# A change to a kernel

A Trainium2 kernel in raw Bass. Each change is traced through the code before it is run; then its result is given, and at the end why.

## The inputs

From the reference program:

~~~python
kernel_name = 'mk_gnn_resnorm_d2_gnn_r32_525ce9'
~~~

The reference program's inputs, by name, type and shape:

~~~text
x: float32 [50000, 64]
src: int32 [50000]
dst: int32 [50000]
edge_attr_32: float32 [50000, 32]
edge_weight: float32 [50000]
L0_gnn_W: float32 [64, 64]
L0_gnn_b: float32 [64]
L1_gnn_W_emb: float32 [32, 64]
L1_gnn_b_emb: float32 [64]
L1_gnn_Wl: float32 [3, 64, 64]
L1_gnn_bl: float32 [3, 64]
L1_gnn_Wr: float32 [3, 64, 64]
L1_gnn_br: float32 [3, 64]
L1_gnn_We: float32 [3, 64, 64]
L1_gnn_att: float32 [3, 64]
L1_gnn_bias: float32 [3, 64]
~~~

## The kernel

This version passes the check below. Parts that the changes do not touch are left out, as marked.

~~~python
from contextlib import ExitStack
import numpy as np
import concourse.bass as bass
from concourse import mybir
F32 = mybir.dt.float32
BF16 = mybir.dt.bfloat16
I32 = mybir.dt.int32
I16 = mybir.dt.int16
ALU = mybir.AluOpType
ACT = mybir.ActivationFunctionType
AX = mybir.AxisListType.X
ds = bass.ds
P = 128
N = 50000
E = 50000
C = 64
R = 32
GAT = 3
LAYERS = 1 + GAT
CH = 16
NCH = -(-E // (P * CH))
ET = NCH * CH
NT = ET
ROWS = ET * P
NTR = -(-N // P)
STEPS = 7
PAIRS = 2 * STEPS
ROUNDS = -(-(ET + NTR - 1) // PAIRS)
K = ROUNDS * PAIRS
W = 68
WGT, LAST, MAXI = C, C + 1, C + 2
SELP = 100
SELQ = ET // SELP
QUAD = 4
QCH = CH // QUAD
UNITS = NT // QUAD
BIG = 1e30
FAR = 1 << 17
SLOPE = 0.2
EPS = 1e-5
PROJ = 3 * C
def w(eng, sem, value):
    if not isinstance(value, int) or value > 0:
        eng.wait_ge(sem, value)
def waits_apart(eng, reached, *waits):
    known = [(sem, v if isinstance(v, int) else eng.to_reg(v)) for sem, v in waits]
    eng.wait_ge(reached, 1)
    for sem, v in known:
        if not isinstance(v, int) or v > 0:
            eng.wait_ge(sem, v)
def chunk_loop(eng, body, layer):
    peeled = 1 if layer == 0 else 0
    body(0, 0)
    for it in range(peeled):
        for k in range(1, 5):
            body(it, k)
    with eng.Fori(peeled, (NCH - 1) // 4) as it:
        for k in range(1, 5):
            body(it, k)
def unit_loop(eng, stages):
    def turn(four, r):
        for s, stage in enumerate(stages):
            if stage is None:
                continue
            if isinstance(four, int) and not 0 <= 4 * four + r - s < UNITS:
                continue
            stage(4 * four + (r - s), (r - s) % 4, four + (r - s) // 4 + 1)
    peeled = -(-(len(stages) - 1) // 4)
    for x in range(peeled):
        for r in range(4):
            turn(x, r)
    with eng.Fori(peeled, UNITS // 4) as it:
        for r in range(4):
            turn(it, r)
    for r in range(len(stages) - 1):
        turn(UNITS // 4, r)
def build(nc, io):
    ctx = ExitStack()
    with ctx:
        def sb(name, shape, dt=F32):
            return ctx.enter_context(nc.sbuf_tensor(name, shape, dt))
        def sem(name):
            return ctx.enter_context(nc.semaphore(name))
        def dram(name, shape, dt=F32):
            return nc.dram_tensor(name, shape, dt, kind="Internal").ap()
        xl_tab = [dram(f"xl_tab{i}", (ROWS, C)) for i in range(2)]
        xr_tab = [dram(f"xr_tab{i}", (ROWS, C)) for i in range(2)]
        x1_tab = dram("x1_tab", (ROWS, C))
        def unit_rows(tab, u):
            return tab.rearrange("(t p) c -> p t c", p=P)[:, ds(QUAD * u, QUAD), :]
        nodes = sb("nodes", [P, NT, W])
# ... lines 92 to 105 left out
        hot = [sb(f"hot{i}", [P, STEPS, P]) for i in range(2)]
        ident = sb("ident", [P, P])
# ... lines 108 to 110 left out
        zeros_b = sb("zeros_b", [1, 512], BF16)
        we = sb("we", [R + 1, GAT, C])
        pw = sb("pw", [C + 1, GAT, PROJ])
        w0 = sb("w0", [C + 1, C])
        att_b = sb("att_b", [P, GAT, C])
        bias_c = sb("bias_c", [C, GAT])
        bias_b = sb("bias_b", [P, C])
# ... lines 118 to 120 left out
        c_self = sb("c_self", [P, NT])
# ... lines 122 to 133 left out
        leaky = sb("leaky", [P, 2, QUAD, C])
        weighted = sb("weighted", [P, 2, QUAD, C])
        stat = sb("stat", [P, 4, 4, QUAD])
        region = sb("region", [P, 8192])
        def part(at, n, shape, rows=P):
            v = region[0:rows, at:at + n]
            names = " ".join("abcd"[:len(shape)])
            return v.rearrange(f"p ({names}) -> p {names}", **dict(zip("abcd", shape)))
# ... lines 142 to 145 left out
        t_self = part(1024, 1024, (4, QUAD, C))
        loaded = part(2048, 1024, (4, QUAD, C))
        projected = part(3072, 3072, (4, QUAD, PROJ))
        h_t = part(6144, 2048, (4, 512), C + 1)
        bank = [ctx.enter_context(nc.psum_tensor(f"bank{i}", [P, 512], F32)) for i in range(8)]
        z_ps = bank[0:2]
        tr_ps = bank[2]
        row_ps = bank[3]
        win_ps = bank[4:6]
        carry_ps = bank[6]
        ht_ps = bank[0:2]
        y_ps = bank[2:4]
        pj_ps = bank[4:8]
        loads = sem("loads")
        consts = sem("consts")
# ... lines 161 to 179 left out
        HALF = E // 8
# ... lines 181 to 202 left out
        before = temp((SELQ, K), BF16, SELP)
        pick = temp((SELQ, K), F32, SELP)
# ... lines 205 to 213 left out
        fold = temp((R,))
# ... lines 215 to 218 left out
        HK = K // 2
        N_LOADS = 28
# ... lines 221 to 250 left out
        res_in = [sem(f"res_in{i}") for i in range(4)]
        row_out = [sem(f"row_out{i}") for i in range(4)]
        norm_out = [sem(f"norm_out{i}") for i in range(4)]
        copy_done = sem("copy_done")
        f_t = sem("f_t")
        f_t_copied = sem("f_t_copied")
        y_done = sem("y_done")
        mean_sum = sem("mean_sum")
        mean_done = sem("mean_done")
        center_done = sem("center_done")
        square_done = sem("square_done")
# ... lines 262 to 264 left out
        norm_done = sem("norm_done")
# ... lines 266 to 270 left out
        h_done = sem("h_done")
        h_t_done = sem("h_t_done")
        h_t_copied = sem("h_t_copied")
        proj_done = sem("proj_done")
# ... lines 275 to 278 left out
        res_added = sem("res_added")
        EVEN = [(NCH + 1) // 2, NCH // 2]
        def gath_target(layer, it, k, q):
            kk = k + NCH * layer
            uses = 2 * it + kk // 2 + 1
            if layer == 0:
                return uses * 16 * QUAD
            return 16 * QUAD * EVEN[kk % 2] + (uses - EVEN[kk % 2]) * 32 * QUAD
        block = ctx.enter_context(nc.Block())
        @block.sync
        def _(sp):
            def load(to, frm):
                sp.dma_start(to, frm).then_inc(loads, 16)
            load(last_i, io["tile_last"])
            load(rows_i[:, 0], io["row_dst"].rearrange("(q p) l -> p q l", p=SELP))
# ... lines 294 to 306 left out
            load(pw[0:C, :, C:2 * C], io["Wr"].rearrange("l k c -> k l c"))
            load(pw[C:C + 1, :, 0:C], io["bl"][None])
            load(pw[C:C + 1, :, C:2 * C], io["br"][None])
            load(w0[0:C, :], io["W0"])
            load(w0[C:C + 1, :], io["b0"][None])
            load(att_b[:, :, :], io["att"][None].to_broadcast([P, GAT, C]))
            load(bias_c[:, :], io["bias_t"])
            load(bias_b[:, :], io["bias"][GAT - 1:GAT, :].to_broadcast([P, C]))
            def edge_phase(layer):
                def idx(it, k):
                    kk = k + NCH * layer
                    w(sp, msg_done, 4 * it + kk - 3)
                    sp.dma_start(edge_idx[:, kk % 4], io["edge_idx"][ds(4 * it + k, 1)].rearrange(
                        "o p a t -> (o p) a t")).then_inc(idx_in[kk % 4], 16)
                def body(it, k):
                    idx(it, k)
                    if layer == 0:
                        return
                    for q in range(QCH):
                        n = 4 * (4 * it + k + NCH * (layer - 1)) + q
                        w(sp, z_done, n - 3)
                        sp.dma_start(attr[:, q, :], io["attr_t"][:, ds((4 * it + k) * CH * P + q * 512, 512)]
                                     ).then_inc(attr_in[q], 16)
                if layer:
                    for s in range(4):
                        sp.wait_ge(row_out[s], PER_LAYER * layer)
                        sp.wait_ge(norm_out[s], PER_LAYER // 2)
                    sp.wait_ge(s_score, UNITS * layer)
                chunk_loop(sp, body, layer)
            def node_phase(layer):
                n0 = UNITS * layer
                cur = (layer - 1) % 2
                nxt = layer % 2
                def fetch(u, s, n):
                    if layer == 0:
                        w(sp, y_done, u - 3)
                        sp.dma_start(loaded[:, s], unit_rows(io["x"], u)).then_inc(row_in[s], 16)
                    else:
                        w(sp, self_part, UNITS * (layer - 1) + u - 3)
                        sp.dma_start(loaded[:, s], unit_rows(xl_tab[cur], u)).then_inc(row_in[s], 16)
                    if layer == GAT:
                        w(sp, res_added, 2 * (u - 3))
                        sp.dma_start(projected[:, s, :, 0:C], unit_rows(x1_tab, u)).then_inc(res_in[s], 16)
                def store_norm(u, s, n):
                    sp.wait_ge(norm_done, (0 if layer == 0 else UNITS) + u + 1)
                    to = x1_tab if layer == 0 else io["out"]
                    sp.dma_start(unit_rows(to, u), h[:, s]).then_inc(norm_out[s], 16)
                def store_proj(u, s, n):
                    sp.wait_ge(proj_copied, 2 * (n0 + u + 1))
                    sp.dma_start(unit_rows(xl_tab[nxt], u), projected[:, s, :, 0:C]).then_inc(row_out[s], 16)
                    sp.dma_start(unit_rows(xr_tab[nxt], u), projected[:, s, :, C:2 * C]).then_inc(row_out[s], 16)
                sp.wait_ge(add_done[1], ROUNDS * (layer + 1) + 1)
                if layer == 0:
                    unit_loop(sp, [fetch, None, None, store_norm, None, store_proj])
                elif layer < GAT:
                    unit_loop(sp, [fetch, None, store_proj])
                else:
                    unit_loop(sp, [fetch, None, None, store_norm])
            for layer in range(LAYERS):
                edge_phase(layer)
                node_phase(layer)
            for s in range(4):
                sp.wait_ge(norm_out[s], PER_LAYER)
        @block.gpsimd
        def _(pool):
            g = nc.gpsimd
            g.memset(ident[:, :], 0.0).then_inc(consts, 1)
            g.memset(zeros_b[:, :], 0.0).then_inc(consts, 1)
            g.memset(zero_row[:, :], 0.0).then_inc(consts, 1)
            g.memset(ones_b, 1.0).then_inc(consts, 1)
            g.memset(mean_c, 0.0).then_inc(consts, 1)
            g.iota(iota_i, pattern=[[1, P]], base=0, channel_multiplier=0).then_inc(consts, 1)
            g.iota(pid_i, pattern=[[0, 1]], base=0, channel_multiplier=1).then_inc(consts, 1)
            g.iota(tile_i, pattern=[[SELP, SELQ]], base=0, channel_multiplier=1).then_inc(consts, 1)
            g.iota(chunk_k, pattern=[[CH, NCH]], base=CH, channel_multiplier=0).then_inc(consts, 1)
            g.iota(round_i, pattern=[[0, NCH], [PAIRS, ROUNDS]], base=PAIRS,
                   channel_multiplier=0).then_inc(consts, 1)
            g.iota(k_i, pattern=[[1, K]], base=0, channel_multiplier=0).then_inc(consts, 1)
            pool.wait_ge(consts, 11)
            g.affine_select(out=ident[:, :], in_=ident[:, :], compare_op=ALU.not_equal, fill=1.0,
# ... lines 387 to 390 left out
            def edge_phase(layer):
                table = io["x"] if layer == 0 else xl_tab[(layer - 1) % 2]
                def body(it, k):
                    kk = k + NCH * layer
                    waits_apart(pool, consts, (idx_in[kk % 4], 16 * (it + kk // 4 + 1)),
                                (msg_done, 4 * it + kk - 1))
                    for t in range(CH):
                        q = (kk % 2) * QCH + t // QUAD
                        pool.indirect_dma_start(
                            gathered[:, kk % 2, t, :], None, table,
                            bass.IndirectOffsetOnAxis(edge_idx[:, kk % 4, 0, t:t + 1], 0),
                        ).then_inc(gat_in[q], 16)
                        if layer:
                            pool.indirect_dma_start(
                                gathered_r[:, kk % 2, t, :], None, xr_tab[(layer - 1) % 2],
                                bass.IndirectOffsetOnAxis(edge_idx[:, kk % 4, 1, t:t + 1], 0),
                            ).then_inc(gat_in[q], 16)
                if layer:
                    for s in range(4):
                        pool.wait_ge(row_out[s], PER_LAYER * layer)
                        pool.wait_ge(norm_out[s], PER_LAYER // 2)
                    pool.wait_ge(s_score, UNITS * layer)
                chunk_loop(pool, body, layer)
            def node_phase(layer):
                n0 = UNITS * (layer - 1)
                def clear(u, s, n):
                    if layer == 0:
                        pool.wait_ge(copy_done, u + 1)
                    else:
                        pool.wait_ge(edge_part, n0 + u + 1)
                    g.tensor_copy(nodes[:, ds(QUAD * u, QUAD), :],
                                  zero_row[:, None, :].to_broadcast([P, QUAD, W])).then_inc(cleared, 1)
                def self_share(u, s, n):
                    pool.wait_ge(row_in[s], 16 * ((UNITS // 4) * layer + n))
                    w(pool, h_done, n0 + u - 3)
                    g.tensor_tensor(t_self[:, s], loaded[:, s],
                                    c_self[:, ds(QUAD * u, QUAD)][:, :, None].to_broadcast([P, QUAD, C]),
                                    ALU.mult).then_inc(self_part, 1)
                if layer == 0:
                    unit_loop(pool, [None, clear, None, None, None, None])
                else:
                    pool.wait_ge(coef_v, 10 * layer)
                    unit_loop(pool, [self_share, clear if layer < GAT else None,
                                     None] + [None] * (layer == GAT))
            for layer in range(LAYERS):
                edge_phase(layer)
                node_phase(layer)
        @block.tensor
        def _(pe):
            mm, tr = nc.tensor.matmul, nc.tensor.transpose
            pe.wait_ge(prep_v, PV["before"])
            for half in range(2):
                for q in range(SELQ):
                    last = mm(bank[half][:, 0:HK], ones_b[:, :], before[:, q, half * HK:(half + 1) * HK],
                              start=q == 0, stop=q == SELQ - 1)
            last.then_inc(prep_t, 1)
            pe.wait_ge(prep_v, PV["pick"])
            for half in range(2):
                for q in range(SELQ):
                    last = mm(bank[2 + half][:, 0:HK], drow[:, q, :], pick[:, q, half * HK:(half + 1) * HK],
                              start=q == 0, stop=q == SELQ - 1)
            last.then_inc(prep_t, 1)
            pe.wait_ge(prep_v, PV["fold"])
            mm(bank[4][0:R, 0:1], fold, attr_sum, start=True, stop=True)
            for n in range(GAT):
# ... lines 456 to 493 left out
            def edge_phase(layer):
                def scores(it, k):
# ... lines 496 to 517 left out
                    tr(row_ps[0:1, 0:CH], scan_f[:, P - 1:P], ident[0:CH, 0:CH])
                    tr(row_ps[0:1, CH:2 * CH], scan_b[:, 0:1], ident[0:CH, 0:CH]).then_inc(ends_t, 1)
                    waits_apart(pe, consts, (rows_done, 3 * (n1 + 1)))
                    tr(row_ps[0:CH, 32:33], fwd_row[:, kk % 2, 0:CH], ident[0:1, 0:1])
                    tr(row_ps[0:CH, 33:34], bwd_row[:, 1:CH + 1], ident[0:1, 0:1]).then_inc(rows_t, 1)
                    waits_apart(pe, consts, (max_done, n1 + 1))
                    tr(row_ps[:, 64:64 + CH], seg_max[:, :], ident[0:CH, 0:CH]).then_inc(max_t, 1)
                def body(it, k):
                    if layer:
                        scores(it, k)
                    if not (isinstance(it, int) and k == 0):
                        rounds(layer, 4 * it + k - 1)
                    carry(layer, it, k)
                if layer:
                    pe.wait_ge(proj_copied, 2 * UNITS * layer)
                chunk_loop(pe, body, layer)
                rounds(layer, NCH - 1)
            def node_phase(layer):
                n0 = UNITS * layer
                def f_transpose(u, s, n):
                    waits_apart(pe, consts, (copy_done, u + 1), (f_t_copied, u - 1), (h_t_copied, u - 3))
                    for t in range(QUAD):
                        last = tr(ht_ps[s % 2][0:C, t * P:(t + 1) * P], h[:, s, t, :], ident[:, :])
                    last.then_inc(f_t, 1)
                def y(u, s, n):
                    pe.wait_ge(f_t_copied, u + 1)
                    pe.wait_ge(row_in[s], 16 * n)
                    w(pe, center_done, u - 1)
                    mm(y_ps[s % 2][:, 0:QUAD * C], ident[:, :], loaded[:, s].rearrange("p a b -> p (a b)"),
                       start=True, stop=True, skip_group_check=True)
                    for t in range(QUAD):
                        last = mm(y_ps[s % 2][:, t * C:(t + 1) * C], h_t[:, s, t * P:(t + 1) * P], w0[:, :],
                                  start=False, stop=True, skip_group_check=True)
                    last.then_inc(y_done, 1)
                def h_transpose(u, s, n):
                    if layer == 0:
                        other = min(u + 3, UNITS) if isinstance(u, int) else u + 3
                        waits_apart(pe, consts, (norm_done, u + 1), (f_t_copied, other), (h_t_copied, u - 1))
                    else:
                        waits_apart(pe, consts, (h_done, n0 - UNITS + u + 1), (h_t_copied, n0 + u - 1))
                    for t in range(QUAD):
                        last = tr(ht_ps[s % 2][0:C, t * P:(t + 1) * P], h[:, s, t, :], ident[:, :])
                    last.then_inc(h_t_done, 1)
                def project(u, s, n):
                    pe.wait_ge(h_t_copied, n0 + u + 1)
                    w(pe, proj_copied, 2 * (n0 + u - 1))
                    for t in range(QUAD):
                        last = mm(pj_ps[2 * (s % 2) + t // 2][:, t % 2 * PROJ:(t % 2 + 1) * PROJ],
                                  h_t[:, s, t * P:(t + 1) * P], pw[:, layer, :],
                                  start=t % 2 == 0, stop=t % 2 == 1, skip_group_check=True)
                    last.then_inc(proj_done, 1)
                pe.wait_ge(add_done[1], ROUNDS * (layer + 1) + 1)
                if layer == 0:
                    unit_loop(pe, [f_transpose, y, None, h_transpose, project, None])
                elif layer < GAT:
                    unit_loop(pe, [h_transpose, project, None])
            for layer in range(LAYERS):
                edge_phase(layer)
                node_phase(layer)
        @block.scalar
        def _(act):
            a = nc.scalar.activation
            act.wait_ge(prep_v, PV["all"])
            def edge_phase(layer):
                def body(it, k):
                    kk = k + NCH * layer
                    n = 4 * it + kk
                    n1 = n - NCH
                    ring = (k % 4) * CH
                    if layer:
                        for q in range(QCH):
                            nq = 4 * n1 + q
                            act.wait_ge(z_done, nq + 1)
                            w(act, leaky_done, nq - 1)
                            a(relu_z[:, q % 2], z_ps[q % 2][:, 0:QUAD * C].rearrange("p (t c) -> p t c", t=QUAD),
                              ACT.Relu, scale=1.0 - SLOPE).then_inc(relu_done, 1)
                        act.wait_ge(arg_done, n1 + 1)
                        w(act, carried, 4 * it + k - 1 + (NCH - 1) * layer)
                        a(rescale[:, :], neg_arg[:, :], ACT.Exp, scale=-1.0).then_inc(rescale_done, 1)
                        act.wait_ge(less_done, n1 + 1)
                        w(act, carry_done, n - 1)
                        a(msg[:, ring:ring + CH, WGT], less_max[:, :], ACT.Exp).then_inc(exp_done, 1)
                        act.wait_ge(exp_done, n1 + 1)
                        for t in range(CH):
                            last = a(msg[:, ring + t, 0:C], gathered[:, kk % 2, t, :], ACT.Copy,
                                     scale=msg[:, ring + t, WGT:WGT + 1])
                    else:
                        w(act, carry_done, n - 1)
                        for t in range(CH):
                            if t % QUAD == 0:
                                act.wait_ge(gat_in[kk % 2 * QCH + t // QUAD],
                                            gath_target(0, it, k, t // QUAD))
                            last = a(msg[:, ring + t, 0:C], gathered[:, kk % 2, t, :], ACT.Copy,
                                     scale=weight[:, ds((4 * it + k) * CH + t, 1)])
                    last.then_inc(msg_done, 1)
                if layer:
                    act.wait_ge(win_done[1], ROUNDS * layer + 1)
                chunk_loop(act, body, layer)
            def node_phase(layer):
                n0 = UNITS * layer
                ln0 = 0 if layer == 0 else UNITS
                def copy_sums(u, s, n):
                    w(act, h_t_done, u - 3)
                    w(act, norm_out[s], 16 * (n - 1))
                    a(h[:, s], nodes[:, ds(QUAD * u, QUAD), 0:C], ACT.Copy).then_inc(copy_done, 1)
                def f_copy(u, s, n):
                    act.wait_ge(f_t, u + 1)
                    w(act, proj_done, u - 3)
                    a(h_t[0:C, s, :], ht_ps[s % 2][0:C, :], ACT.Copy).then_inc(f_t_copied, 1)
                def square(u, s, n):
                    act.wait_ge(center_done, ln0 + u + 1)
                    w(act, var_done, ln0 + u - 1)
                    a(leaky[:, s % 2], h[:, s], ACT.Square).then_inc(square_done, 1)
                    act.wait_ge(var_done, ln0 + u + 1)
                    a(stat[:, s, 2], stat[:, s, 1], ACT.Sqrt, bias=eps_c[:, 0:1], scale=1.0 / C).then_inc(dev_done, 1)
                def h_copy(u, s, n):
                    act.wait_ge(h_t_done, n0 + u + 1)
                    w(act, proj_done, n0 + u - 3)
                    if layer:
                        a(h_t[0:C, s, :], ht_ps[s % 2][0:C, :], ACT.Relu,
                          bias=bias_c[:, layer - 1:layer]).then_inc(h_t_copied, 1)
                    else:
                        act.wait_ge(y_done, u + 1)
                        a(h_t[0:C, s, :], ht_ps[s % 2][0:C, :], ACT.Copy).then_inc(h_t_copied, 1)
                def proj_copy(u, s, n):
                    act.wait_ge(proj_done, n0 + u + 1)
                    w(act, s_leaky, n0 + u - 3)
                    w(act, row_out[s], PER_LAYER * layer + 32 * (n - 1))
                    for b in range(2):
                        a(projected[:, s, 2 * b:2 * b + 2, :],
                          pj_ps[2 * (s % 2) + b][:, 0:2 * PROJ].rearrange("p (t c) -> p t c", t=2),
                          ACT.Copy).then_inc(proj_copied, 1)
                if layer:
                    act.wait_ge(coef_v, 10 * (layer - 1) + 4)
                    a(c_edge[:, :], c_edge[:, :], ACT.Exp).then_inc(coef_a, 1)
                    a(c_self[:, :], c_self[:, :], ACT.Exp).then_inc(coef_a, 1)
                else:
                    act.wait_ge(add_done[1], ROUNDS + 1)
                    act.wait_ge(msg_done, NCH)
                if layer == 0:
                    unit_loop(act, [copy_sums, f_copy, square, h_copy, proj_copy, None])
                elif layer < GAT:
                    unit_loop(act, [h_copy, proj_copy, None])
                else:
                    unit_loop(act, [None, square, None, None])
            for layer in range(LAYERS):
                edge_phase(layer)
                node_phase(layer)
        @block.vector
        def _(dve):
            v = nc.vector
            step = [0]
            def seq(ins):
                step[0] += 1
                ins.then_inc(prep_v, 1)
                dve.wait_ge(prep_v, step[0])
            dve.wait_ge(loads, 16 * N_LOADS)
            dve.wait_ge(consts, 13)
            seq(v.tensor_copy(iota_f[:, :], iota_i))
            seq(v.tensor_copy(part_id[:, :], pid_i))
# ... lines 678 to 755 left out
            seq(v.memset(h_t[C:C + 1, :, :], 1.0))
            seq(v.memset(bwd_row[:, :], -BIG))
            seq(v.memset(eps_c[:, :], EPS))
            for s in (*hot_done, *win_done, *add_done):
                v.memset(less_max[:, 0:1], 0.0).then_inc(s, 1)
                dve.wait_ge(s, 1)
            seq(v.memset(spare, 0.0))
# ... lines 763 to 877 left out
            def node_phase(layer):
# ... lines 879 to 881 left out
                def coefficients():
                    base = [10 * (layer - 1)]
                    def cs(ins):
                        base[0] += 1
                        ins.then_inc(coef_v, 1)
                        dve.wait_ge(coef_v, base[0])
                    t1 = hot[0][:, :, :].rearrange("p a b -> p (a b)")[:, 0:NT]
                    t2 = hot[1][:, :, :].rearrange("p a b -> p (a b)")[:, 0:NT]
                    dve.wait_ge(add_done[0], ROUNDS * (layer + 1) + 1)
                    dve.wait_ge(add_done[1], ROUNDS * (layer + 1) + 1)
                    cs(v.tensor_scalar(t1, nodes[:, :, LAST], BIG, BIG, ALU.mult, ALU.subtract))
                    cs(v.tensor_tensor(t1, t1, nodes[:, :, MAXI], ALU.add))
                    cs(v.tensor_tensor(t2, t1, self_score[:, :], ALU.max))
                    v.tensor_tensor(c_edge[:, :], t1, t2, ALU.subtract)
                    cs(v.tensor_tensor(c_self[:, :], self_score[:, :], t2, ALU.subtract))
                    dve.wait_ge(coef_a, 2 * layer)
                    cs(v.tensor_tensor(t1, c_edge[:, :], nodes[:, :, WGT], ALU.mult))
                    cs(v.tensor_tensor(t1, t1, c_self[:, :], ALU.add))
                    cs(v.tensor_scalar(t1, t1, 1e-16, None, ALU.add))
                    cs(v.reciprocal(t2, t1))
                    cs(v.tensor_tensor(c_edge[:, :], c_edge[:, :], t2, ALU.mult))
                    cs(v.tensor_tensor(c_self[:, :], c_self[:, :], t2, ALU.mult))
                def new_rows(u, s, n):
                    if layer < GAT:
                        w(dve, h_t_done, n0 + u - 3)
                    else:
                        w(dve, norm_out[s], PER_LAYER // 2 + 16 * (n - 1))
                    q = ds(QUAD * u, QUAD)
                    v.tensor_tensor(h[:, s], nodes[:, q, 0:C],
                                    c_edge[:, q][:, :, None].to_broadcast([P, QUAD, C]),
                                    ALU.mult).then_inc(edge_part, 1)
                    dve.wait_ge(edge_part, nn + u + 1)
                    dve.wait_ge(self_part, nn + u + 1)
                    v.tensor_tensor(h[:, s], h[:, s], t_self[:, s], ALU.add).then_inc(h_done, 1)
                def norm_center(u, s, y):
                    w(dve, norm_done, ln0 + u - 3)
                    v.tensor_reduce(stat[:, s, 0], y, AX, ALU.add).then_inc(mean_sum, 1)
                    dve.wait_ge(mean_sum, ln0 + u + 1)
                    v.tensor_scalar(stat[:, s, 3], stat[:, s, 0], -1.0 / C, None, ALU.mult).then_inc(mean_done, 1)
                    dve.wait_ge(mean_done, ln0 + u + 1)
                    v.tensor_tensor(h[:, s], y, stat[:, s, 3][:, :, None].to_broadcast([P, QUAD, C]),
                                    ALU.add).then_inc(center_done, 1)
                def center0(u, s, n):
                    dve.wait_ge(y_done, u + 1)
                    dve.wait_ge(f_t, u + 1)
                    norm_center(u, s, y_ps[s % 2][:, 0:QUAD * C].rearrange("p (t c) -> p t c", t=QUAD))
                def center3(u, s, n):
                    dve.wait_ge(h_done, nn + u + 1)
                    v.tensor_tensor(h[:, s], h[:, s], bias_b[:, None, :].to_broadcast([P, QUAD, C]),
                                    ALU.add).then_inc(res_added, 1)
                    dve.wait_ge(res_added, 2 * u + 1)
                    dve.wait_ge(res_in[s], 16 * n)
                    v.tensor_tensor(h[:, s], h[:, s], projected[:, s, :, 0:C], ALU.add).then_inc(res_added, 1)
                    dve.wait_ge(res_added, 2 * u + 2)
                    norm_center(u, s, h[:, s])
                def scale(u, s, n):
                    dve.wait_ge(square_done, ln0 + u + 1)
                    v.tensor_reduce(stat[:, s, 1], leaky[:, s % 2], AX, ALU.add).then_inc(var_done, 1)
                    dve.wait_ge(dev_done, ln0 + u + 1)
                    v.reciprocal(stat[:, s, 3], stat[:, s, 2]).then_inc(inv_done, 1)
                    dve.wait_ge(inv_done, ln0 + u + 1)
                    v.tensor_tensor(h[:, s], h[:, s], stat[:, s, 3][:, :, None].to_broadcast([P, QUAD, C]),
                                    ALU.mult).then_inc(norm_done, 1)
                def self_scores(u, s, n):
                    dve.wait_ge(proj_copied, 2 * (n0 + u + 1))
                    w(dve, s_att, n0 + u - 1)
                    z = projected[:, s, :, 2 * C:]
                    v.scalar_tensor_tensor(out=relu_z[:, s % 2], in0=z, scalar=SLOPE, in1=z, op0=ALU.mult,
                                           op1=ALU.max).then_inc(s_leaky, 1)
                    dve.wait_ge(s_leaky, n0 + u + 1)
                    w(dve, s_score, n0 + u - 1)
                    v.tensor_tensor(weighted[:, s % 2], relu_z[:, s % 2],
                                    att_b[:, layer:layer + 1, :].to_broadcast([P, QUAD, C]),
                                    ALU.mult).then_inc(s_att, 1)
                    dve.wait_ge(s_att, n0 + u + 1)
                    v.tensor_reduce(self_score[:, ds(QUAD * u, QUAD)], weighted[:, s % 2], AX,
                                    ALU.add).then_inc(s_score, 1)
                if layer == 0:
                    unit_loop(dve, [None, center0, scale, None, None, self_scores])
                elif layer < GAT:
                    coefficients()
                    unit_loop(dve, [new_rows, None, self_scores])
                else:
                    coefficients()
                    unit_loop(dve, [new_rows, center3, scale, None])
            for layer in range(LAYERS):
                edge_phase(layer)
                node_phase(layer)
PER_LAYER = 32 * (UNITS // 4)
PE = mybir.EngineType.PE
DVE = mybir.EngineType.DVE
PV = {"before": 12, "pick": 23, "fold": 31, "we": 33, "all": 71}
def kernel(**inputs):
    import concourse.bacc as bacc
    from concourse.bass_utils import run_bass_kernel_spmd
    a = {k: np.ascontiguousarray(v) for k, v in inputs.items()}
    pad = ROWS - E
    def padded(v, fill):
        return np.pad(v, [(0, pad)] + [(0, 0)] * (v.ndim - 1), constant_values=fill)
    def columns(v):
        return np.ascontiguousarray(v.reshape(ET, P).T)
    dst, src = padded(a["dst"], FAR), padded(a["src"], 0)
    dst_g = padded(a["dst"], 0)
    after = np.concatenate([dst[1:], [-1]]).astype(np.int32)
# ... lines 986 to 990 left out
    ins = {
        "x": padded(a["x"], 0),
        "edge_idx": np.ascontiguousarray(
            np.stack([src, dst_g]).reshape(2, NCH, CH, P).transpose(1, 3, 0, 2)),
        "tile_last": np.ascontiguousarray(dst[P - 1::P].reshape(SELQ, SELP).T),
        "row_dst": dst.reshape(ET, P), "row_clast": c_last.reshape(ET, P), "row_cnext": c_next.reshape(ET, P),
# ... lines 997 to 1008 left out
    io = {k: nc.dram_tensor(f"in_{k}", v.shape, mybir.dt.from_np(v.dtype), kind="ExternalInput").ap()
          for k, v in ins.items()}
    io["out"] = nc.dram_tensor("out_x", (ROWS, C), F32, kind="ExternalOutput").ap()
# ... lines 1012 to 1015 left out
~~~

## The check

Each version is built for the chip and then run in the instruction-level simulator with its race detector on. The run must end, and the outputs must be finite and agree with the reference within bounds. A version can fail by a data race, a semaphore race, a deadlock, NaN or inf, wrong values, a read of memory that it has not written, or a refusal by the build. The simulator fills memory that was never written with NaN and refuses most reads of bytes that still belong to an earlier tile.

## Change 1, to the kernel above

~~~diff
--- before.py
+++ after.py
@@ -38,6 +38,7 @@
 FAR = 1 << 17
 SLOPE = 0.2
 EPS = 1e-5
+Y = 96
 PROJ = 3 * C
 def w(eng, sem, value):
     if not isinstance(value, int) or value > 0:
@@ -59,21 +60,20 @@
             body(it, k)
 def unit_loop(eng, stages):
     def turn(four, r):
-        for s, stage in enumerate(stages):
-            if stage is None:
+        for lag, stage in stages:
+            if isinstance(four, int) and not 0 <= 4 * four + r - lag < UNITS:
                 continue
-            if isinstance(four, int) and not 0 <= 4 * four + r - s < UNITS:
-                continue
-            stage(4 * four + (r - s), (r - s) % 4, four + (r - s) // 4 + 1)
-    peeled = -(-(len(stages) - 1) // 4)
+            stage(4 * four + (r - lag), (r - lag) % 4, four + (r - lag) // 4 + 1)
+    lags = max(lag for lag, _ in stages)
+    peeled = -(-lags // 4) + 1
     for x in range(peeled):
         for r in range(4):
             turn(x, r)
     with eng.Fori(peeled, UNITS // 4) as it:
         for r in range(4):
             turn(it, r)
-    for r in range(len(stages) - 1):
-        turn(UNITS // 4, r)
+    for r in range(lags):
+        turn(UNITS // 4 + r // 4, r % 4)
 def build(nc, io):
     ctx = ExitStack()
     with ctx:
@@ -111,7 +111,7 @@
         zeros_b = sb("zeros_b", [1, 512], BF16)
         we = sb("we", [R + 1, GAT, C])
         pw = sb("pw", [C + 1, GAT, PROJ])
-        w0 = sb("w0", [C + 1, C])
+        w0 = sb("w0", [C + 1, Y])
         att_b = sb("att_b", [P, GAT, C])
         bias_c = sb("bias_c", [C, GAT])
         bias_b = sb("bias_b", [P, C])
@@ -147,6 +147,10 @@
         loaded = part(2048, 1024, (4, QUAD, C))
         projected = part(3072, 3072, (4, QUAD, PROJ))
         h_t = part(6144, 2048, (4, 512), C + 1)
+        sums = hot[0][:, 0:4, :].rearrange("p a (b c) -> p (a b) c", c=C).rearrange(
+            "p (s t) c -> p s t c", s=2)
+        centered = [t_self, part(6144, 1024, (4, QUAD, C))]
+        normed = [h, part(7168, 1024, (4, QUAD, C))]
         bank = [ctx.enter_context(nc.psum_tensor(f"bank{i}", [P, 512], F32)) for i in range(8)]
         z_ps = bank[0:2]
         tr_ps = bank[2]
@@ -307,8 +311,8 @@
             load(pw[0:C, :, C:2 * C], io["Wr"].rearrange("l k c -> k l c"))
             load(pw[C:C + 1, :, 0:C], io["bl"][None])
             load(pw[C:C + 1, :, C:2 * C], io["br"][None])
-            load(w0[0:C, :], io["W0"])
-            load(w0[C:C + 1, :], io["b0"][None])
+            load(w0[0:C, 0:C], io["W0"])
+            load(w0[C:C + 1, 0:C], io["b0"][None])
             load(att_b[:, :, :], io["att"][None].to_broadcast([P, GAT, C]))
             load(bias_c[:, :], io["bias_t"])
             load(bias_b[:, :], io["bias"][GAT - 1:GAT, :].to_broadcast([P, C]))
@@ -345,23 +349,22 @@
                         w(sp, self_part, UNITS * (layer - 1) + u - 3)
                         sp.dma_start(loaded[:, s], unit_rows(xl_tab[cur], u)).then_inc(row_in[s], 16)
                     if layer == GAT:
-                        w(sp, res_added, 2 * (u - 3))
                         sp.dma_start(projected[:, s, :, 0:C], unit_rows(x1_tab, u)).then_inc(res_in[s], 16)
                 def store_norm(u, s, n):
                     sp.wait_ge(norm_done, (0 if layer == 0 else UNITS) + u + 1)
                     to = x1_tab if layer == 0 else io["out"]
-                    sp.dma_start(unit_rows(to, u), h[:, s]).then_inc(norm_out[s], 16)
+                    sp.dma_start(unit_rows(to, u), normed[layer // GAT][:, s]).then_inc(norm_out[s], 16)
                 def store_proj(u, s, n):
                     sp.wait_ge(proj_copied, 2 * (n0 + u + 1))
                     sp.dma_start(unit_rows(xl_tab[nxt], u), projected[:, s, :, 0:C]).then_inc(row_out[s], 16)
                     sp.dma_start(unit_rows(xr_tab[nxt], u), projected[:, s, :, C:2 * C]).then_inc(row_out[s], 16)
                 sp.wait_ge(add_done[1], ROUNDS * (layer + 1) + 1)
                 if layer == 0:
-                    unit_loop(sp, [fetch, None, None, store_norm, None, store_proj])
+                    unit_loop(sp, [(0, fetch), (9, store_norm), (13, store_proj)])
                 elif layer < GAT:
-                    unit_loop(sp, [fetch, None, store_proj])
+                    unit_loop(sp, [(0, fetch), (8, store_proj)])
                 else:
-                    unit_loop(sp, [fetch, None, None, store_norm])
+                    unit_loop(sp, [(0, fetch), (9, store_norm)])
             for layer in range(LAYERS):
                 edge_phase(layer)
                 node_phase(layer)
@@ -423,15 +426,24 @@
                 def self_share(u, s, n):
                     pool.wait_ge(row_in[s], 16 * ((UNITS // 4) * layer + n))
                     w(pool, h_done, n0 + u - 3)
-                    g.tensor_tensor(t_self[:, s], loaded[:, s],
-                                    c_self[:, ds(QUAD * u, QUAD)][:, :, None].to_broadcast([P, QUAD, C]),
-                                    ALU.mult).then_inc(self_part, 1)
+                    ins = g.tensor_tensor(t_self[:, s], loaded[:, s],
+                                          c_self[:, ds(QUAD * u, QUAD)][:, :, None].to_broadcast([P, QUAD, C]),
+                                          ALU.mult)
+                    if layer < GAT:
+                        ins.then_inc(self_part, 1)
+                        return
+                    ins.then_inc(res_added, 1)
+                    res = projected[:, s, :, 0:C]
+                    pool.wait_ge(res_in[s], 16 * n)
+                    g.tensor_tensor(res, res, bias_b[:, None, :].to_broadcast([P, QUAD, C]),
+                                    ALU.add).then_inc(res_added, 1)
+                    pool.wait_ge(res_added, 2 * (u + 1))
+                    g.tensor_tensor(t_self[:, s], t_self[:, s], res, ALU.add).then_inc(self_part, 1)
                 if layer == 0:
-                    unit_loop(pool, [None, clear, None, None, None, None])
+                    unit_loop(pool, [(1, clear)])
                 else:
                     pool.wait_ge(coef_v, 10 * layer)
-                    unit_loop(pool, [self_share, clear if layer < GAT else None,
-                                     None] + [None] * (layer == GAT))
+                    unit_loop(pool, [(2, self_share)] + ([(3, clear)] if layer < GAT else []))
             for layer in range(LAYERS):
                 edge_phase(layer)
                 node_phase(layer)
@@ -535,42 +547,42 @@
             def node_phase(layer):
                 n0 = UNITS * layer
                 def f_transpose(u, s, n):
-                    waits_apart(pe, consts, (copy_done, u + 1), (f_t_copied, u - 1), (h_t_copied, u - 3))
+                    waits_apart(pe, consts, (copy_done, u + 1), (f_t_copied, u))
                     for t in range(QUAD):
-                        last = tr(ht_ps[s % 2][0:C, t * P:(t + 1) * P], h[:, s, t, :], ident[:, :])
+                        last = tr(ht_ps[0][0:C, t * P:(t + 1) * P], sums[:, s % 2, t, :], ident[:, :])
                     last.then_inc(f_t, 1)
                 def y(u, s, n):
                     pe.wait_ge(f_t_copied, u + 1)
                     pe.wait_ge(row_in[s], 16 * n)
                     w(pe, center_done, u - 1)
-                    mm(y_ps[s % 2][:, 0:QUAD * C], ident[:, :], loaded[:, s].rearrange("p a b -> p (a b)"),
-                       start=True, stop=True, skip_group_check=True)
                     for t in range(QUAD):
-                        last = mm(y_ps[s % 2][:, t * C:(t + 1) * C], h_t[:, s, t * P:(t + 1) * P], w0[:, :],
-                                  start=False, stop=True, skip_group_check=True)
-                    last.then_inc(y_done, 1)
+                        mm(y_ps[s % 2][:, t * Y:(t + 1) * Y], h_t[:, s % 2, t * P:(t + 1) * P], w0[:, :],
+                           start=t == 0, stop=True, skip_group_check=True)
+                    mm(y_ps[s % 2][:, 0:QUAD * Y].rearrange("p (t c) -> p t c", t=QUAD)[:, :, 0:C],
+                       ident[:, :], loaded[:, s], start=False, stop=True,
+                       skip_group_check=True).then_inc(y_done, 1)
                 def h_transpose(u, s, n):
                     if layer == 0:
-                        other = min(u + 3, UNITS) if isinstance(u, int) else u + 3
-                        waits_apart(pe, consts, (norm_done, u + 1), (f_t_copied, other), (h_t_copied, u - 1))
+                        waits_apart(pe, consts, (norm_done, u + 1), (h_t_copied, u))
                     else:
                         waits_apart(pe, consts, (h_done, n0 - UNITS + u + 1), (h_t_copied, n0 + u - 1))
                     for t in range(QUAD):
-                        last = tr(ht_ps[s % 2][0:C, t * P:(t + 1) * P], h[:, s, t, :], ident[:, :])
+                        last = tr(ht_ps[1 if layer == 0 else s % 2][0:C, t * P:(t + 1) * P], h[:, s, t, :],
+                                  ident[:, :])
                     last.then_inc(h_t_done, 1)
                 def project(u, s, n):
                     pe.wait_ge(h_t_copied, n0 + u + 1)
                     w(pe, proj_copied, 2 * (n0 + u - 1))
                     for t in range(QUAD):
                         last = mm(pj_ps[2 * (s % 2) + t // 2][:, t % 2 * PROJ:(t % 2 + 1) * PROJ],
-                                  h_t[:, s, t * P:(t + 1) * P], pw[:, layer, :],
+                                  h_t[:, 2 + s % 2, t * P:(t + 1) * P], pw[:, layer, :],
                                   start=t % 2 == 0, stop=t % 2 == 1, skip_group_check=True)
                     last.then_inc(proj_done, 1)
                 pe.wait_ge(add_done[1], ROUNDS * (layer + 1) + 1)
                 if layer == 0:
-                    unit_loop(pe, [f_transpose, y, None, h_transpose, project, None])
+                    unit_loop(pe, [(3, y), (11, project), (1, f_transpose), (9, h_transpose)])
                 elif layer < GAT:
-                    unit_loop(pe, [h_transpose, project, None])
+                    unit_loop(pe, [(6, project), (4, h_transpose)])
             for layer in range(LAYERS):
                 edge_phase(layer)
                 node_phase(layer)
@@ -617,28 +629,27 @@
                 n0 = UNITS * layer
                 ln0 = 0 if layer == 0 else UNITS
                 def copy_sums(u, s, n):
-                    w(act, h_t_done, u - 3)
-                    w(act, norm_out[s], 16 * (n - 1))
-                    a(h[:, s], nodes[:, ds(QUAD * u, QUAD), 0:C], ACT.Copy).then_inc(copy_done, 1)
+                    w(act, f_t, u - 1)
+                    a(sums[:, s % 2], nodes[:, ds(QUAD * u, QUAD), 0:C], ACT.Copy).then_inc(copy_done, 1)
                 def f_copy(u, s, n):
                     act.wait_ge(f_t, u + 1)
-                    w(act, proj_done, u - 3)
-                    a(h_t[0:C, s, :], ht_ps[s % 2][0:C, :], ACT.Copy).then_inc(f_t_copied, 1)
+                    w(act, y_done, u - 1)
+                    a(h_t[0:C, s % 2, :], ht_ps[0][0:C, :], ACT.Copy).then_inc(f_t_copied, 1)
                 def square(u, s, n):
                     act.wait_ge(center_done, ln0 + u + 1)
                     w(act, var_done, ln0 + u - 1)
-                    a(leaky[:, s % 2], h[:, s], ACT.Square).then_inc(square_done, 1)
+                    a(leaky[:, s % 2], centered[layer // GAT][:, s], ACT.Square).then_inc(square_done, 1)
+                def deviation(u, s, n):
                     act.wait_ge(var_done, ln0 + u + 1)
                     a(stat[:, s, 2], stat[:, s, 1], ACT.Sqrt, bias=eps_c[:, 0:1], scale=1.0 / C).then_inc(dev_done, 1)
                 def h_copy(u, s, n):
                     act.wait_ge(h_t_done, n0 + u + 1)
-                    w(act, proj_done, n0 + u - 3)
+                    w(act, proj_done, n0 + u - 1)
                     if layer:
-                        a(h_t[0:C, s, :], ht_ps[s % 2][0:C, :], ACT.Relu,
+                        a(h_t[0:C, 2 + s % 2, :], ht_ps[s % 2][0:C, :], ACT.Relu,
                           bias=bias_c[:, layer - 1:layer]).then_inc(h_t_copied, 1)
                     else:
-                        act.wait_ge(y_done, u + 1)
-                        a(h_t[0:C, s, :], ht_ps[s % 2][0:C, :], ACT.Copy).then_inc(h_t_copied, 1)
+                        a(h_t[0:C, 2 + s % 2, :], ht_ps[1][0:C, :], ACT.Copy).then_inc(h_t_copied, 1)
                 def proj_copy(u, s, n):
                     act.wait_ge(proj_done, n0 + u + 1)
                     w(act, s_leaky, n0 + u - 3)
@@ -655,11 +666,12 @@
                     act.wait_ge(add_done[1], ROUNDS + 1)
                     act.wait_ge(msg_done, NCH)
                 if layer == 0:
-                    unit_loop(act, [copy_sums, f_copy, square, h_copy, proj_copy, None])
+                    unit_loop(act, [(2, f_copy), (10, h_copy), (5, square), (7, deviation),
+                                    (12, proj_copy), (0, copy_sums)])
                 elif layer < GAT:
-                    unit_loop(act, [h_copy, proj_copy, None])
+                    unit_loop(act, [(5, h_copy), (7, proj_copy)])
                 else:
-                    unit_loop(act, [None, square, None, None])
+                    unit_loop(act, [(7, deviation), (5, square)])
             for layer in range(LAYERS):
                 edge_phase(layer)
                 node_phase(layer)
@@ -756,6 +768,7 @@
             seq(v.memset(h_t[C:C + 1, :, :], 1.0))
             seq(v.memset(bwd_row[:, :], -BIG))
             seq(v.memset(eps_c[:, :], EPS))
+            seq(v.memset(w0[:, C:], 0.0))
             for s in (*hot_done, *win_done, *add_done):
                 v.memset(less_max[:, 0:1], 0.0).then_inc(s, 1)
                 dve.wait_ge(s, 1)
@@ -901,76 +914,82 @@
                     cs(v.reciprocal(t2, t1))
                     cs(v.tensor_tensor(c_edge[:, :], c_edge[:, :], t2, ALU.mult))
                     cs(v.tensor_tensor(c_self[:, :], c_self[:, :], t2, ALU.mult))
-                def new_rows(u, s, n):
+                def edge_share(u, s, n):
                     if layer < GAT:
                         w(dve, h_t_done, n0 + u - 3)
-                    else:
-                        w(dve, norm_out[s], PER_LAYER // 2 + 16 * (n - 1))
                     q = ds(QUAD * u, QUAD)
                     v.tensor_tensor(h[:, s], nodes[:, q, 0:C],
                                     c_edge[:, q][:, :, None].to_broadcast([P, QUAD, C]),
                                     ALU.mult).then_inc(edge_part, 1)
+                def new_rows(u, s, n):
                     dve.wait_ge(edge_part, nn + u + 1)
                     dve.wait_ge(self_part, nn + u + 1)
                     v.tensor_tensor(h[:, s], h[:, s], t_self[:, s], ALU.add).then_inc(h_done, 1)
-                def norm_center(u, s, y):
+                def rows_of(s):
+                    if layer == 0:
+                        return y_ps[s % 2][:, 0:QUAD * Y].rearrange("p (t c) -> p t c", t=QUAD)[:, :, 0:C]
+                    return h[:, s]
+                def total(u, s, n):
+                    if layer == 0:
+                        dve.wait_ge(y_done, u + 1)
+                    else:
+                        dve.wait_ge(h_done, nn + u + 1)
+                    v.tensor_reduce(stat[:, s, 0], rows_of(s), AX, ALU.add).then_inc(mean_sum, 1)
+                def center(u, s, n):
+                    dve.wait_ge(mean_sum, ln0 + u + 1)
                     w(dve, norm_done, ln0 + u - 3)
-                    v.tensor_reduce(stat[:, s, 0], y, AX, ALU.add).then_inc(mean_sum, 1)
-                    dve.wait_ge(mean_sum, ln0 + u + 1)
-                    v.tensor_scalar(stat[:, s, 3], stat[:, s, 0], -1.0 / C, None, ALU.mult).then_inc(mean_done, 1)
-                    dve.wait_ge(mean_done, ln0 + u + 1)
-                    v.tensor_tensor(h[:, s], y, stat[:, s, 3][:, :, None].to_broadcast([P, QUAD, C]),
-                                    ALU.add).then_inc(center_done, 1)
-                def center0(u, s, n):
-                    dve.wait_ge(y_done, u + 1)
-                    dve.wait_ge(f_t, u + 1)
-                    norm_center(u, s, y_ps[s % 2][:, 0:QUAD * C].rearrange("p (t c) -> p t c", t=QUAD))
-                def center3(u, s, n):
-                    dve.wait_ge(h_done, nn + u + 1)
-                    v.tensor_tensor(h[:, s], h[:, s], bias_b[:, None, :].to_broadcast([P, QUAD, C]),
-                                    ALU.add).then_inc(res_added, 1)
-                    dve.wait_ge(res_added, 2 * u + 1)
-                    dve.wait_ge(res_in[s], 16 * n)
-                    v.tensor_tensor(h[:, s], h[:, s], projected[:, s, :, 0:C], ALU.add).then_inc(res_added, 1)
-                    dve.wait_ge(res_added, 2 * u + 2)
-                    norm_center(u, s, h[:, s])
-                def scale(u, s, n):
+                    v.scalar_tensor_tensor(out=centered[layer // GAT][:, s],
+                                           in0=stat[:, s, 0][:, :, None].to_broadcast([P, QUAD, C]),
+                                           scalar=-1.0 / C, in1=rows_of(s), op0=ALU.mult,
+                                           op1=ALU.add).then_inc(center_done, 1)
+                def variance(u, s, n):
                     dve.wait_ge(square_done, ln0 + u + 1)
                     v.tensor_reduce(stat[:, s, 1], leaky[:, s % 2], AX, ALU.add).then_inc(var_done, 1)
+                def inverse(u, s, n):
                     dve.wait_ge(dev_done, ln0 + u + 1)
                     v.reciprocal(stat[:, s, 3], stat[:, s, 2]).then_inc(inv_done, 1)
+                def scale(u, s, n):
                     dve.wait_ge(inv_done, ln0 + u + 1)
-                    v.tensor_tensor(h[:, s], h[:, s], stat[:, s, 3][:, :, None].to_broadcast([P, QUAD, C]),
+                    if layer == 0:
+                        w(dve, h_t_done, u - 3)
+                    w(dve, norm_out[s], (PER_LAYER // 2 if layer else 0) + 16 * (n - 1))
+                    v.tensor_tensor(normed[layer // GAT][:, s], centered[layer // GAT][:, s],
+                                    stat[:, s, 3][:, :, None].to_broadcast([P, QUAD, C]),
                                     ALU.mult).then_inc(norm_done, 1)
-                def self_scores(u, s, n):
+                def self_leaky(u, s, n):
                     dve.wait_ge(proj_copied, 2 * (n0 + u + 1))
                     w(dve, s_att, n0 + u - 1)
                     z = projected[:, s, :, 2 * C:]
                     v.scalar_tensor_tensor(out=relu_z[:, s % 2], in0=z, scalar=SLOPE, in1=z, op0=ALU.mult,
                                            op1=ALU.max).then_inc(s_leaky, 1)
+                def self_att(u, s, n):
                     dve.wait_ge(s_leaky, n0 + u + 1)
                     w(dve, s_score, n0 + u - 1)
                     v.tensor_tensor(weighted[:, s % 2], relu_z[:, s % 2],
                                     att_b[:, layer:layer + 1, :].to_broadcast([P, QUAD, C]),
                                     ALU.mult).then_inc(s_att, 1)
+                def self_sum(u, s, n):
                     dve.wait_ge(s_att, n0 + u + 1)
                     v.tensor_reduce(self_score[:, ds(QUAD * u, QUAD)], weighted[:, s % 2], AX,
                                     ALU.add).then_inc(s_score, 1)
                 if layer == 0:
-                    unit_loop(dve, [None, center0, scale, None, None, self_scores])
+                    unit_loop(dve, [(8, inverse), (4, total), (13, self_leaky), (8, scale), (13, self_att),
+                                    (4, center), (6, variance), (13, self_sum)])
                 elif layer < GAT:
                     coefficients()
-                    unit_loop(dve, [new_rows, None, self_scores])
+                    unit_loop(dve, [(8, self_leaky), (2, edge_share), (8, self_att), (3, new_rows),
+                                    (8, self_sum)])
                 else:
                     coefficients()
-                    unit_loop(dve, [new_rows, center3, scale, None])
+                    unit_loop(dve, [(8, inverse), (4, total), (2, edge_share), (8, scale), (3, new_rows),
+                                    (4, center), (6, variance)])
             for layer in range(LAYERS):
                 edge_phase(layer)
                 node_phase(layer)
 PER_LAYER = 32 * (UNITS // 4)
 PE = mybir.EngineType.PE
 DVE = mybir.EngineType.DVE
-PV = {"before": 12, "pick": 23, "fold": 31, "we": 33, "all": 71}
+PV = {"before": 12, "pick": 23, "fold": 31, "we": 33, "all": 72}
 def kernel(**inputs):
     import concourse.bacc as bacc
     from concourse.bass_utils import run_bass_kernel_spmd
~~~

### Trace

1. Hunks in order.
 - `Y = 96`.
 - `unit_loop` takes (lag, stage) pairs, with a new peel and tail.
 - `w0` becomes [65, 96], and its loads go to columns 0:C.
 - New views: `sums` over `hot[0]`, `centered` (t_self, region 6144..7168), `normed` (h, region 7168..8192).
 - SP: new lags, the `res_added` wait dropped, `store_norm` reads `normed`.
 - Pool: layer 3 adds bias and residual into `t_self`.
 - PE: `f_transpose` in bank 0, `h_transpose` of layer 0 in bank 1, `y` reordered, `h_t` slots split 0-1 and 2-3.
 - ACT: `copy_sums` into `sums`, `deviation` split from `square`.
 - DVE: `w0` memset, stages split, `center` fused, `PV["all"]` 72.

2. Loop counts. NCH = 25, NT = 400, UNITS = 100. With lags 13, `peeled` is 5 and the Fori runs 5..24. The first looped u at lag 13 is 20-13 = 7, so no `u - 3` goes negative. The tail has r = 0..12, and `25 + r // 4` gives T = 100..112; T = 112 at lag 13 is u = 99, while lag 0 is dropped by `< UNITS`. With lags 1 (Pool, layer 0) the peel is 2 and the tail is T = 100, u = 99. With lags 8 the loop starts at 12, so u >= 4. Every unit runs once, and n = u // 4 + 1.

3. Does layer 0 deadlock? Write T for the turn.
 - PE T: y(T-3) needs f_copy(T-3) (ACT T-1) and center(T-5) (DVE T-1). project(T-11) needs h_copy(T-11) (ACT T-1) and proj_copy(T-13) (ACT T-1). f_transpose(T-1) needs copy_sums(T-1) (ACT T-1) and f_copy(T-2), the first stage of ACT T, which itself needs f_transpose(T-2) of PE T-1. h_transpose(T-9) needs scale(T-9) (DVE T-1) and h_copy(T-10), second on ACT T, which needs PE T-1.
 - ACT T: square(T-5), deviation(T-7), proj_copy(T-12) need DVE or PE turn T-1; copy_sums(T) needs f_transpose(T-2).
 - DVE T: inverse(T-8), total(T-4), variance(T-6), self_leaky(T-13) need turn T-1; center(T-4) needs scale(T-8), issued before it in the same turn.
 - SP: fetch(T) needs y(T-4), PE T-1.
 Every edge goes to an earlier turn, or to an earlier stage whose own needs are earlier. No cycle.

4. Layers 1 and 2: self_share(T-2) needs new_rows(T-6), DVE T-3; edge_share(T-2) needs h_transpose(T-6), PE T-2; new_rows(T-3) needs self_share(T-3), Pool T-1; h_transpose(T-4) needs DVE T-1; project(T-6), h_copy(T-5), proj_copy(T-7) need T-1. Layer 3: total(T-4) needs new_rows(T-4), DVE T-1; scale(T-8) needs store_norm(T-12), SP T-3. Acyclic as well.

5. Is `hot[0]` free when `copy_sums` writes it? ACT first waits `add_done[1]` at ROUNDS + 1. The body of `rounds` and the DVE edge phase are left out; the same wait already lets ACT read `nodes`, the sums made from the hot matmuls. The view is 4*128 = 512 floats = 2 x 4 x 64. Reuse of a slot: `w(act, f_t, u - 1)` covers f_transpose(u-2). The next layer's writes come from DVE, which has by then waited on y and its successors for all units. Ordered.

6. `y`: columns t*96, 384 of 512 in one bank. t = 0 has start, clearing the bank's bits; t = 1..3 find clear bits and overwrite; the identity matmul, over [4 step 96, 64], finds set bits and adds. This is the flag rule of the Trainium skill's PSUM page. Result x + F·W0 + b0. Who writes w0 columns 64..95? `seq(v.memset(w0[:, C:], 0.0))`, and ACT waits all 72 before the chain that leads to `y`. One added seq takes 71 to 72; the earlier marks come from seqs before it, as far as the printed place shows. `y_done` sits on the matmul that reads `loaded`, so fetch(u+4) stays ordered.

7. `h_t`: f_copy(u) waits `y_done` u-1, which is y(u-2), the last reader of slot s%2; h_copy waits project(u-2). Row C was set to 1.0 in all four slots. The removed `h_t_copied, u - 3` and `y_done` waits guarded sharing that is gone. Bank 0 is rewritten only after `f_t_copied` u, bank 1 after `h_t_copied` u, y banks after center(u-2), pj banks after proj_copy(u-2). No bank is held by two engines.

8. `center`: in0 broadcast from SBUF, in1 the only PSUM input, so the one-PSUM-input rule holds; sum * (-1/64) + y. `mean_sum` is waited first. `centered` slot s is last read by scale(u-4), and `norm_done` u-3 is waited; square(u-4) precedes that. total(u) now writes `stat[s,0]` before that wait: its reader center(u-4) was issued at turn u, and variance(u-4) at turn u+2 waited on the square of it, so it has ended.

9. Layer 3 `edge_share` lost its `norm_out` wait and writes h[s], read by center(u-4) two turns earlier. Is that ordered? The stores now read `normed[1]`, not h. At turn u+2, total(u-2) before edge_share waits `h_done` of new_rows(u-2), issued after center(u-4) on the strict FIFO queue. So the read has ended.

10. `normed` in scale: layer 0 waits `h_t_done` u-3 and `norm_out` 16(n-1); layer 3 waits 400 + 16(n-1), and 16*25 = 400. Views at 6144 and 7168 end at 8192; `h_t` is not read in layer 3, and layer 2's projects ended before through `proj_copied`.

11. Pool layer 3: two increments of `res_added` per unit and a wait for 2(u+1), met only by both. Then the third op raises `self_part`. The fetch of u+4 waits for that count, so both `loaded` and the residual slot have been read; the dropped wait is replaced. `res_in[s]` 16n: the next DMA on that slot cannot be issued earlier. No PSUM operand on Pool.

12. Stat chain: deviation(u) waits variance(u), issued after inverse(u-4), so `stat[s,2]` is free; inverse(u) follows center(u)'s wait on scale(u-4). `leaky` slots wait `var_done` u-1.

13. Nothing found remains open. The riskiest access is `sums` over `hot[0]`, closed by `act.wait_ge(add_done[1], ROUNDS + 1)`, with the same-queue h[s] reuse in layer 3 next, closed by total's `h_done` wait. Growth is 128 bytes per partition. Forecast: it passes.

Verdict before the run: it passes the check (chance of passing: 86 in 100).

### Result

The version passed the check.

## Why change 1 passed

A near version deadlocked:

~~~text
DeadlockException: Deadlock detected!
simulate(): machine quiescent with 30 timeline(s) still parked — deadlock:
  core 0 I-149: parked on SemWait { wait: SyncWait { sync_type: semaphore, id: 176, ant_name: Some("norm_done"), wait_mode: sem_ge_imm, wait_value: Some(1), wait_reg: None }, receive_overhead_ns: 0 }
  core 0 I-19541: parked on SemWait { wait: SyncWait { sync_type: semaphore, id: 171, ant_name: Some("center_done"), wait_mode: sem_ge_imm, wait_value: Some(5), wait_reg: None }, receive_overhead_ns: 4 }
[cut]
~~~

From that version to this one:

~~~diff
--- before.py
+++ after.py
@@ -974,6 +974,6 @@
                                     ALU.add).then_inc(s_score, 1)
                 if layer == 0:
-                    unit_loop(dve, [(4, total), (13, self_leaky), (4, center), (13, self_att), (8, inverse),
-                                    (6, variance), (13, self_sum), (8, scale)])
+                    unit_loop(dve, [(8, inverse), (4, total), (13, self_leaky), (8, scale), (13, self_att),
+                                    (4, center), (6, variance), (13, self_sum)])
                 elif layer < GAT:
                     coefficients()
@@ -982,6 +982,6 @@
                 else:
                     coefficients()
-                    unit_loop(dve, [(2, edge_share), (4, total), (3, new_rows), (8, inverse), (4, center),
-                                    (6, variance), (8, scale)])
+                    unit_loop(dve, [(8, inverse), (4, total), (2, edge_share), (8, scale), (3, new_rows),
+                                    (4, center), (6, variance)])
             for layer in range(LAYERS):
                 edge_phase(layer)
~~~

A stage of the new pipeline may wait on an earlier turn, on a stage issued earlier in the same turn on its own queue, or, as `f_transpose` and `h_transpose` do for `f_copy` and `h_copy` on ACT, on a same-turn stage of another queue that itself needs only earlier turns. The tightest place is `w(dve, norm_done, ln0 + u - 3)` in `center`: it asks for `scale(u-4)`. With lags 4 and 8, `center(T-4)` and `scale(T-8)` share DVE turn T. The list `(8, inverse), (4, total), (13, self_leaky), (8, scale), (13, self_att), (4, center)` issues `scale` first, so the wait can be met. The rule comes from the code; the Trainium skill adds that VectorE's queue is strict FIFO.

The near version put `(4, center)` before `(8, inverse)` and `(8, scale)`. At turn 8 `center(4)` waits for `norm_done` 1, which only `scale(0)` gives, and that stands behind it. The message fits: I-19541 parked on `center_done` 5 is `square(4)` or `y(6)`, which both wait for that value. I-149 on `norm_done` 1 may be `center(4)` or `store_norm(0)`, since both wait for that value and no engine is named; `h_transpose(0)` waits for it too, but stands behind the parked `y(6)` on PE.

Layer 3's near list has the same inversion: `center(4)` there would wait for `norm_done` 101, ahead of `scale(0)`. That deadlock was not run, as layer 0 stops first.

On a chip. No chip run of this version is shown, and a pass in the simulator leaves that open.

The trace in hindsight. The forecast was right. Step 3 decided it: "center(T-4) needs scale(T-8), issued before it in the same turn" is the very edge that the near version reverses. Step 4 leaves that edge out for layer 3; the printed list closes it, since `(8, scale)` also precedes `(4, center)` there. Step 13 names `sums` over `hot[0]` as the riskiest access, while the near run shows the stage order to be the narrow point. Step 5 rests partly on the left-out `rounds` and edge-phase lines, and step 6 on left-out seq lines for the 72 count; the passing run settles both for the simulator.

To carry over. When stages of a software pipeline are reordered within one engine's turn, compute for each wait which unit must have signalled and in which turn that stage runs; if it is the same turn on the same queue, the signalling stage must come earlier in the list.
